# Q/K/V preparation spread over more stages, with shared-tag tiles and one issue chain for the Pool engine's work

A Trainium2 kernel in Tile, reviewed for correctness before it was run.

## The reference

~~~python
import numpy as np
import jax
import jax.numpy as jnp
def _softmax(x, axis=-1):
    return jax.nn.softmax(x, axis=axis)
def _gelu(x):
    return jax.nn.gelu(x, approximate=True)
def _silu(x):
    return jax.nn.silu(x)
def _sigmoid(x):
    return jax.nn.sigmoid(x)
def _layernorm(x, axis=-1, eps=1e-05):
    m = jnp.mean(x, axis=axis, keepdims=True)
    v = jnp.var(x, axis=axis, keepdims=True)
    return (x - m) / jnp.sqrt(v + eps)
def _scatter_add(tgt, idx, src, axis=0):
    return tgt.at[idx].add(src)
def _segment_sum(src, seg, n):
    return jax.ops.segment_sum(src, seg, n)
kernel_name = 'mk_prb_d1_jaxref_r8_c9dc63'
def setup_inputs(seed: int=0):
    np.random.seed(seed)
    _w = jnp.asarray
    def _L0_attn_setup():
        import jax, jax.numpy as jnp
        import numpy as np
        HEADS = 16
        SCALE = 8.0
        EPS = 1e-12
        def _l2norm(t):
            n = jnp.sqrt(jnp.sum(t * t, axis=-1, keepdims=True))
            return t / jnp.maximum(n, EPS)
        key = jax.random.key(seed)
        k0, k1, k2, k3, k4 = jax.random.split(key, 5)
        b, n, d = (1, 512, 128)
        w_scale = 1.0 / np.sqrt(d)
        return {'x': jax.random.normal(k0, (b, n, d), dtype=jnp.float32), 'Wq': jax.random.normal(k1, (d, d), dtype=jnp.float32) * w_scale, 'Wk': jax.random.normal(k2, (d, d), dtype=jnp.float32) * w_scale, 'Wv': jax.random.normal(k3, (d, d), dtype=jnp.float32) * w_scale, 'Wo': jax.random.normal(k4, (d, d), dtype=jnp.float32) * w_scale}
    _L0_attn_in = _L0_attn_setup()
    def _L0_ffn_setup():
        import jax, jax.numpy as jnp
        import numpy as np
        B, S, H, M, E, K = (4, 256, 128, 512, 8, 2)
        key = jax.random.key(seed)
        ks = jax.random.split(key, 6)
        x = jax.random.normal(ks[0], (B, S, H), dtype=jnp.float32)
        Wr = jax.random.normal(ks[1], (E, H), dtype=jnp.float32) * (1.0 / np.sqrt(H))
        W1 = jax.random.normal(ks[2], (E, M, H), dtype=jnp.float32) * np.sqrt(2.0 / (H + M))
        b1 = jax.random.normal(ks[3], (E, M), dtype=jnp.float32) * 1e-06
        W2 = jax.random.normal(ks[4], (E, H, M), dtype=jnp.float32) * np.sqrt(2.0 / (H + M))
        b2 = jax.random.normal(ks[5], (E, H), dtype=jnp.float32) * 1e-06
        return {'x': x, 'Wr': Wr, 'W1': W1, 'b1': b1, 'W2': W2, 'b2': b2}
    _L0_ffn_in = _L0_ffn_setup()
    _d = {'L0_attn_x': _L0_attn_in['x'], 'L0_attn_Wq': _L0_attn_in['Wq'], 'L0_attn_Wk': _L0_attn_in['Wk'], 'L0_attn_Wv': _L0_attn_in['Wv'], 'L0_attn_Wo': _L0_attn_in['Wo'], 'L0_ffn_Wr': _L0_ffn_in['Wr'], 'L0_ffn_W1': _L0_ffn_in['W1'], 'L0_ffn_b1': _L0_ffn_in['b1'], 'L0_ffn_W2': _L0_ffn_in['W2'], 'L0_ffn_b2': _L0_ffn_in['b2']}
    _x0 = _d['L0_attn_x']
    _d['L0_attn_x'] = jax.random.normal(jax.random.fold_in(jax.random.key(seed), 1), (16, 512, 128), dtype=_x0.dtype)
    del _x0
    return _d
def reference(L0_attn_x, L0_attn_Wq, L0_attn_Wk, L0_attn_Wv, L0_attn_Wo, L0_ffn_Wr, L0_ffn_W1, L0_ffn_b1, L0_ffn_W2, L0_ffn_b2):
    def _L0_attn_ref(x, Wq, Wk, Wv, Wo):
        import jax, jax.numpy as jnp
        import numpy as np
        HEADS = 16
        SCALE = 8.0
        EPS = 1e-12
        def _l2norm(t):
            n = jnp.sqrt(jnp.sum(t * t, axis=-1, keepdims=True))
            return t / jnp.maximum(n, EPS)
        b, n, d = x.shape
        h = HEADS
        dh = d // h
        def proj(W):
            y = jnp.einsum('bnd,df->bnf', x, W)
            return y.reshape(b, n, h, dh).transpose(0, 2, 1, 3)
        q, k, v = (proj(Wq), proj(Wk), proj(Wv))
        q = _l2norm(q)
        k = _l2norm(k)
        sim = jnp.einsum('bhid,bhjd->bhij', q, k) * SCALE
        mask_value = -jnp.finfo(sim.dtype).max
        causal = jnp.triu(jnp.ones((n, n), dtype=bool), 1)
        sim = jnp.where(causal, mask_value, sim)
        attn = jax.nn.softmax(sim, axis=-1)
        o = jnp.einsum('bhij,bhjd->bhid', attn, v)
        o = o.transpose(0, 2, 1, 3).reshape(b, n, d)
        return jnp.einsum('bnf,fd->bnd', o, Wo)
    def _L0_ffn_ref(x, Wr, W1, b1, W2, b2):
        import jax, jax.numpy as jnp
        import numpy as np
        B, S, H, M, E, K = (4, 256, 128, 512, 8, 2)
        logits = jnp.einsum('bsh,eh->bse', x, Wr)
        probs = jax.nn.softmax(logits, axis=-1)
        top_v, top_i = jax.lax.top_k(probs, K)
        top_v = top_v / jnp.sum(top_v, axis=-1, keepdims=True)
        out = jnp.zeros_like(x)
        for e in range(E):
            w_e = jnp.sum(jnp.where(top_i == e, top_v, 0.0), axis=-1)
            h = jnp.einsum('bsh,mh->bsm', x, W1[e]) + b1[e]
            h = jax.nn.gelu(h, approximate=False)
            y = jnp.einsum('bsm,hm->bsh', h, W2[e]) + b2[e]
            out = out + y * w_e[..., None]
        return out
    x = L0_attn_x
    xn = _layernorm(x, axis=-1)
    x = x + _L0_attn_ref(xn, L0_attn_Wq, L0_attn_Wk, L0_attn_Wv, L0_attn_Wo) + _L0_ffn_ref(xn, L0_ffn_Wr, L0_ffn_W1, L0_ffn_b1, L0_ffn_W2, L0_ffn_b2)
    return x
_drawn_inputs = setup_inputs
def setup_inputs(seed=0):
    import zlib
    import numpy as np
    out = dict(_drawn_inputs(seed))
    spreads = {}
    factors = {}
    for name, (base, spread) in spreads.items():
        noise = np.random.default_rng([zlib.crc32(name.encode()), seed]).standard_normal(out[name].shape)
        drawn = base * np.exp(spread * noise) if base else spread * noise
        out[name] = jnp.asarray(drawn.astype(out[name].dtype))
    for name, factor in factors.items():
        out[name] = (out[name] * factor).astype(out[name].dtype)
    return out
~~~

## The kernel before

This version passed the check below.

~~~python
from contextlib import ExitStack
import concourse.bass as bass
import concourse.tile as tile
from concourse import mybir
from concourse.bass import ts
from concourse.masks import make_identity
from concourse._compat import with_exitstack
F32 = mybir.dt.float32
I32 = mybir.dt.int32
AF = mybir.ActivationFunctionType
ALU = mybir.AluOpType
AX = mybir.AxisListType
PSUM = bass.MemoryType.PSUM
HEADS = 16
SCALE = 8.0
L2_EPS = 1e-12
LN_EPS = 1e-5
@with_exitstack
def attention_moe_kernel(
    ctx: ExitStack,
    tc: tile.TileContext,
    x: bass.AP,
    wq: bass.AP,
    wk: bass.AP,
    wv: bass.AP,
    wo: bass.AP,
    wrT: bass.AP,
    w1T: bass.AP,
    b1T: bass.AP,
    w2T: bass.AP,
    b2: bass.AP,
    out: bass.AP,
):
    nc = tc.nc
    B, S, D = x.shape
    E = wrT.shape[1]
    M = w1T.shape[2]
    P = 128
    NC = S // P
    NM = M // P
    DH = D // HEADS
    VW = 12
    TB = 32
    NQKV = 3 * D
    NG = 4
    GB = 4
    LAG = 2
    PAIR = 5
    PER = NG // 2 * PAIR
    T = B * S
    NT = B * NC
    BT = 2 * P
    NB = 2 * T // BT + E - 1
    NR = 3
    NFILL = -(-NB * BT // (P * NR))
    SLOTS = NFILL * P * NR
    ROW = D + 2
    FIRST = B - 3
    const = ctx.enter_context(tc.tile_pool(name="const", bufs=1))
    keep = ctx.enter_context(tc.tile_pool(name="keep", bufs=1))
    x_sb = []
    def load_x(b):
        t = keep.tile([P, NC, D], F32, tag=f"x{b}", name=f"x{b}")
        nc.sync.dma_start(t, x[b].rearrange("(c p) d -> p c d", p=P))
        x_sb.append(t)
    wall = const.tile([P, NQKV], F32, name="wall")
    wr_sb = const.tile([P, 32], F32, name="wr_sb")
    wo_sb = const.tile([P, D], F32, name="wo_sb")
    b1_sb = const.tile([P, E, NM], F32, name="b1_sb")
    nc.vector.memset(wr_sb, 0.0)
    nc.scalar.dma_start(wr_sb[:, :E], wrT)
    for n, w in enumerate((wq, wk, wv)):
        nc.scalar.dma_start(wall[:, n * D : (n + 1) * D], w)
    nc.scalar.dma_start(wo_sb, wo)
    nc.scalar.dma_start(b1_sb, b1T)
    for b in range(B):
        load_x(b)
    dram = ctx.enter_context(
        tc.tile_pool(name="dram", bufs=1, space=bass.MemoryType.DRAM)
    )
    slots = dram.tile([SLOTS, ROW], F32, name="slots")
    results = dram.tile([2 * T, D], F32, name="results")
    ident = const.tile([P, P], F32, name="ident")
    make_identity(nc, ident)
    hm4 = const.tile([P, NG, P // (NG * DH)], F32, name="hm4")
    nc.gpsimd.memset(hm4, 1.0)
    for sign, base in ((1, 0), (-1, DH - 1)):
        nc.gpsimd.affine_select(
            out=hm4,
            in_=hm4,
            compare_op=ALU.is_ge,
            fill=0.0,
            base=base,
            pattern=[[-sign * DH, NG], [-sign * NG * DH, P // (NG * DH)]],
            channel_multiplier=sign,
        )
    hmask = const.tile([P, NG], F32, name="hmask")
    nc.vector.tensor_reduce(hmask, hm4, AX.X, ALU.add)
    causal = const.tile([P, P], F32, name="causal")
    nc.gpsimd.memset(causal, 1.0)
    nc.gpsimd.affine_select(
        out=causal, in_=causal, compare_op=ALU.is_ge, fill=0.0, base=0,
        pattern=[[1, P]], channel_multiplier=-1,
    )
    tri = const.tile([P, E, E], F32, name="tri")
    nc.gpsimd.memset(tri, 1.0)
    nc.gpsimd.affine_select(
        out=tri,
        in_=tri,
        compare_op=ALU.is_gt,
        fill=0.0,
        base=0,
        pattern=[[1, E], [-1, E]],
        channel_multiplier=0,
    )
    xnT2 = [
        keep.tile([P, 2, S], F32, tag=f"xnT{b}", name=f"xnT{b}") for b in range(0, B, 2)
    ]
    xnT = [xnT2[b // 2][:, b % 2] for b in range(B)]
    wsel = keep.tile([P, 2, NT], F32, name="wsel")
    pos = keep.tile([P, 2, NT], I32, name="pos")
    bexp = keep.tile([P, NB], F32, name="bexp")
    bexp_i = keep.tile([P, NB], I32, name="bexp_i")
    bias1 = keep.tile([P, NB, NM], F32, name="bias1")
    pool = lambda name, bufs, **kw: ctx.enter_context(
        tc.tile_pool(name=name, bufs=bufs, **kw)
    )
    p1 = pool("p1", 1)
    p2 = pool("p2", 2)
    sm = pool("sm", 2)
    exp_p = pool("exp_p", 8)
    ps_sim = pool("ps_sim", 3, space=PSUM)
    ps_av = pool("ps_av", 1, space=PSUM)
    ps_m = pool("ps_m", 1, space=PSUM)
    av = ps_av.tile([P, S], F32, name="av")
    nc.vector.memset(av, 0.0)
    def misc(name):
        return ps_m.tile([P, 512], F32, tag="misc", name=name)
    vaugs = [
        p1.tile([P, NC, HEADS, VW], F32, tag=f"vaug{n}", name=f"vaug{n}") for n in range(2)
    ]
    rctx = ExitStack()
    rs = rctx.enter_context(tc.tile_pool(name="rs", bufs=1))
    rows_all = rs.tile([P, NT, ROW], F32, name="rows")
    rows = [rows_all[:, b * NC : (b + 1) * NC] for b in range(B)]
    lg = rs.tile([P, NT, E], F32, name="lg")
    sels = [rs.tile([P, NT, E], F32, tag=f"sel{k}", name=f"sel{k}") for k in range(2)]
    st = rs.tile([P, NT, 6], F32, name="st")
    rstd = rs.tile([P, NT], F32, name="rstd")
    shift = rs.tile([P, NT], F32, name="shift")
    ones = rs.tile([P, P], F32, name="ones")
    upper = rs.tile([P, P], F32, name="upper")
    count_up = rs.tile([P, NB], I32, name="count_up")
    iota_b = rs.tile([P, NB], F32, name="iota_b")
    steps_bt = rs.tile([P, T // BT], F32, name="steps_bt")
    back_e = rs.tile([P, E], F32, name="back_e")
    def scratch(name, n):
        return rs.tile([P, NB * E], F32, tag="scratch", name=name, bufs=2)[:, :n]
    def stats(b):
        for c in range(NC):
            nc.vector.bn_stats(st[:, b * NC + c], x_sb[b][:, c])
    def scales(b0, b1):
        cols = slice(b0 * NC, b1 * NC)
        n = (b1 - b0) * NC
        dif = sm.tile([P, n], F32, tag="dif", name=f"dif{b0}")
        var = sm.tile([P, n], F32, tag="var", name=f"var{b0}")
        even, odd = st[:, cols, 1], st[:, cols, 4]
        nc.vector.tensor_sub(dif, even, odd)
        nc.vector.tensor_mul(var, dif, dif)
        nc.vector.scalar_tensor_tensor(
            var, var, D / 4.0, st[:, cols, 2], ALU.mult, ALU.add
        )
        nc.vector.tensor_add(var, var, st[:, cols, 5])
        nc.vector.tensor_scalar(var, var, 1.0 / D, LN_EPS, ALU.mult, ALU.add)
        nc.scalar.activation(var, var, AF.Sqrt)
        nc.vector.reciprocal(rstd[:, cols], var)
        nc.vector.tensor_add(dif, even, odd)
        nc.vector.scalar_tensor_tensor(
            shift[:, cols], dif, -0.5, rstd[:, cols], ALU.mult, ALU.mult
        )
    def normalise(b):
        half = ps_sim.tile([P, 2, S], F32, tag="sim", name=f"xnt{b}")
        for n in range(2):
            for c in range(NC):
                i = (b + n) * NC + c
                nc.scalar.activation(
                    rows[b + n][:, c, :D], x_sb[b + n][:, c], AF.Identity,
                    bias=shift[:, i : i + 1], scale=rstd[:, i : i + 1],
                )
            for c in range(NC):
                nc.tensor.transpose(half[:, n, ts(c, P)], rows[b + n][:, c, :D], ident)
            if n or not b:
                to = xnT2[b // 2] if b else xnT[n]
                (nc.vector.tensor_copy if b % 4 else nc.scalar.copy)(
                    to, half if b else half[:, n]
                )
    def logits(b0):
        lt = misc(f"lt{b0}")
        for g in range(GB):
            nc.tensor.matmul(
                lt[32 * g : 32 * g + 32], wr_sb, xnT[b0 + g], start=True, stop=True
            )
        ltT = scratch(f"ltT{b0}", S)
        nc.vector.tensor_copy(ltT, lt)
        pt = misc(f"lg{b0}")
        for c in range(NC):
            nc.tensor.transpose(pt[:, ts(c, P)], ltT[:, ts(c, P)], ident)
        nc.vector.tensor_copy(
            lg[:, b0 * NC : (b0 + GB) * NC].rearrange("p (g c) e -> p c g e", g=GB),
            pt.rearrange("p (c g w) -> p c g w", g=GB, w=32)[:, :, :, :E],
        )
    def route():
        three = [P, NT, E]
        wide = lambda t: t.unsqueeze(2).to_broadcast(three)
        tops = [rs.tile([P, NT], F32, name=f"mx{k}") for k in range(2)]
        at = rs.tile([P, NT], F32, name="at")
        have = {}
        def per_expert(name):
            return scratch(name, NT * E).rearrange("p (n e) -> p n e", e=E)
        def best(k):
            seen = have["rest"] if k else lg
            nc.vector.tensor_reduce(tops[k], seen, AX.X, ALU.max)
            val = have["val"] = per_expert(f"val{k}")
            nc.vector.tensor_tensor(val, seen, wide(tops[k]), ALU.is_equal)
        def pick(k):
            val = have["val"]
            nc.vector.tensor_mul(val, val, back_e.unsqueeze(1).to_broadcast(three))
            nc.vector.tensor_reduce(at, val, AX.X, ALU.max)
        def mark(k):
            nc.vector.tensor_tensor(sels[k], have["val"], wide(at), ALU.is_equal)
            if not k:
                nc.vector.tensor_scalar(
                    rows_all[:, :, D + 1], at, -1.0, float(E), ALU.mult, ALU.add
                )
                rest = have["rest"] = per_expert("rest")
                nc.vector.scalar_tensor_tensor(
                    rest, sels[0], -3.0e38, lg, ALU.mult, ALU.add
                )
        def weights():
            pr = have["pr"] = per_expert("pr")
            nc.vector.tensor_sub(pr, lg, wide(tops[0]))
            nc.scalar.activation(pr, pr, AF.Exp)
            for k in range(2):
                nc.vector.tensor_sub(wsel[:, k], tops[k], tops[0])
            nc.scalar.activation(wsel, wsel, AF.Exp)
        def shares():
            sums = rs.tile([P, NT], F32, name="sums")
            each = sums.unsqueeze(1).to_broadcast([P, 2, NT])
            nc.vector.tensor_reduce(sums, have["pr"], AX.X, ALU.add)
            nc.vector.reciprocal(sums, sums)
            nc.vector.tensor_mul(wsel, wsel, each)
            nc.vector.tensor_add(sums, wsel[:, 0], wsel[:, 1])
            nc.vector.reciprocal(sums, sums)
            nc.vector.tensor_mul(wsel, wsel, each)
        picks = [lambda f=f, k=k: f(k) for k in range(2) for f in (best, pick, mark)]
        return picks, [weights, shares]
    def place():
        have = {}
        def per_expert(name, n=NT):
            return scratch(name, n * E).rearrange("p (n e) -> p n e", e=E)
        def new(name, shape):
            return rs.tile(shape, F32, tag=name, name=name)
        def count():
            both = have["both"] = per_expert("both")
            nc.vector.tensor_add(both, sels[0], sels[1])
            have["half"] = ps_sim.tile([P, 2, S], F32, tag="sim", name="before")
            cnt = have["cnt"] = new("cnt", [NT, E])
            for e in range(E):
                nc.tensor.matmul(
                    have["half"][:NT, 1, e : e + 1], both[:, :, e], ones[:, 0:1],
                    start=True, stop=True,
                )
            nc.vector.tensor_copy(cnt, have["half"][:NT, 1, :E])
        def before():
            cnt = have["cnt"]
            early = per_expert("early")[:NT]
            nc.vector.tensor_mul(
                early,
                cnt.unsqueeze(1).to_broadcast([NT, NT, E]),
                upper[:NT, :NT].unsqueeze(2).to_broadcast([NT, NT, E]),
            )
            total = misc("total")
            nc.tensor.matmul(total[:, :E], ones[:NT], cnt, start=True, stop=True)
            out = have["half"][:, 0].rearrange("p (n e) -> p n e", e=E)
            nc.tensor.matmul(out, upper, have["both"], start=True, stop=False)
            nc.tensor.matmul(out, ones[:NT], early, start=False, stop=True)
            tot = have["tot"] = new("tot", [P, E])
            nc.vector.tensor_copy(tot, total[:, :E])
        def starts():
            many = T // BT
            more = scratch("more", E * many).rearrange("p (e n) -> p e n", n=many)
            nblk, start, end = (new(n, [P, E]) for n in ("nblk", "start", "end"))
            nc.vector.tensor_tensor(
                more,
                have["tot"].unsqueeze(2).to_broadcast([P, E, many]),
                steps_bt.unsqueeze(1).to_broadcast([P, E, many]),
                ALU.is_gt,
            )
            nc.vector.tensor_reduce(nblk, more, AX.X, ALU.add)
            sq = new("sq", [P, E, E])
            nc.vector.tensor_mul(sq, tri, nblk.unsqueeze(1).to_broadcast([P, E, E]))
            nc.vector.tensor_reduce(start, sq, AX.X, ALU.add)
            nc.vector.tensor_add(end, start, nblk)
            nc.vector.tensor_single_scalar(start, start, float(BT), ALU.mult)
            have.update(start=start, end=end)
        def slot():
            have["slot"] = per_expert("slot")
            nc.vector.tensor_add(
                have["slot"],
                have["half"][:, 0].rearrange("p (n e) -> p n e", e=E),
                have["start"].unsqueeze(1).to_broadcast([P, NT, E]),
            )
        def choose(k):
            mine = per_expert(f"mine{k}")
            at = new("slot_k", [P, NT])
            nc.vector.tensor_mul(mine, have["slot"], sels[k])
            nc.vector.tensor_reduce(at, mine, AX.X, ALU.add)
            nc.vector.tensor_copy(pos[:, k], at)
            if k:
                sends.extend(
                    lambda k=k, i=i: send(k, i) for i in range(NT) for k in range(2)
                )
        def owners():
            past = per_expert("past", NB)
            nc.vector.tensor_tensor(
                past,
                iota_b.unsqueeze(2).to_broadcast([P, NB, E]),
                have["end"].unsqueeze(1).to_broadcast([P, NB, E]),
                ALU.is_ge,
            )
            nc.vector.tensor_reduce(bexp, past, AX.X, ALU.add)
            nc.vector.tensor_scalar_min(bexp, bexp, float(E - 1))
            nc.vector.tensor_copy(bexp_i, bexp)
        def bias(m):
            if not m:
                have["own"] = per_expert("own", NB)
                nc.vector.tensor_tensor(
                    have["own"],
                    bexp.unsqueeze(2).to_broadcast([P, NB, E]),
                    iota_b[:, :E].unsqueeze(1).to_broadcast([P, NB, E]),
                    ALU.is_equal,
                )
            part_m = per_expert(f"part_m{m}", NB)
            nc.vector.tensor_mul(
                part_m, have["own"],
                b1_sb[:, :, m].unsqueeze(1).to_broadcast([P, NB, E]),
            )
            nc.vector.tensor_reduce(bias1[:, :, m], part_m, AX.X, ALU.add)
        return [count, before, starts, slot, lambda: choose(0), lambda: choose(1)], [
            owners
        ] + [lambda m=m: bias(m) for m in range(NM)]
    selects, sends = [], []
    def send(k, i):
        with tc.issue_after(selects[-1].ins):
            dma = nc.gpsimd.indirect_dma_start(
                slots[:, :],
                bass.IndirectOffsetOnAxis(ap=pos[:, k, i : i + 1], axis=0),
                rows[i // NC][:, i % NC],
                None,
            )
        apart(dma, "sent")
    def apart(ins, group):
        tc.declare_no_dep(ins.ins, group=group, reason="rows of their own")
        tc.add_to_no_dep_group(group, ins.ins)
    W1, W2, W3 = P, 2 * P, 3 * P
    stages, sums_of = [], []
    for r in range(0, NG, 2):
        stages += [
            ((r, 0, 0),), ((r, 1, 0), (r, 3, W3)), ((r, 2, 0), (r + 1, 2, W2)),
            ((r + 1, 0, 0),), ((r + 1, 1, 0), (r + 1, 3, W3)),
        ]
        n = len(stages) - PAIR
        sums_of += [
            ((n, 0),), ((n + 1, 0), (n + 1, 1)), ((n + 2, 0),),
            ((n + 3, 0), (n + 2, 1)), ((n + 4, 0), (n + 4, 1)),
        ]
    live, plan = {}, {}
    PROJ = (-17, -13, -11, -9)
    def at_stage(t, step):
        plan.setdefault(t, []).append(step)
    def prep(b):
        t0 = PER * b
        s = live[b] = {}
        vaug = s["vaug"] = vaugs[b % 2]
        def proj(c):
            if not c:
                s["qkv"] = p2.tile([P, NC, NQKV], F32, tag="qkv", name=f"qkv{b}")
            pp = misc(f"proj{b}_{c}")
            for g in range(NG):
                at = slice(32 * g, 32 * g + 32)
                nc.tensor.matmul(
                    pp[at, :NQKV], xnT[b][:, ts(NG * c + g, 32)], wall,
                    start=True, stop=True,
                )
            nc.scalar.copy(s["qkv"][:, c], pp[:, :NQKV])
        heads = lambda t: t.rearrange("p c (h d) -> p c h d", d=DH)
        def squares():
            qkn = s["qkn"] = p1.tile([P, NC, 2 * D], F32, tag="qkn", name=f"qkn{b}")
            qk = s["qkv"][:, :, : 2 * D]
            nc.gpsimd.tensor_mul(qkn, qk, qk)
        def values():
            nc.gpsimd.tensor_copy(
                vaug[:, :, :, 0:DH], heads(s["qkv"][:, :, 2 * D : 3 * D])
            )
        n = NC * 2 * HEADS
        def sums():
            s["ss"] = sm.tile([P, n], F32, tag="ss", name=f"ss{b}", bufs=1)
            nc.vector.tensor_reduce(
                s["ss"].rearrange("p (c h) -> p c h", c=NC), heads(s["qkn"]), AX.X, ALU.add
            )
        def root_start():
            ss = s["ss"]
            y = s["rn"] = sm.tile([P, n], F32, tag="rn", name=f"rn{b}", bufs=1)
            nc.vector.tensor_scalar_max(ss, ss, L2_EPS * L2_EPS)
            nc.vector.tensor_scalar(
                y.bitcast(I32), ss.bitcast(I32), -0.5, float(0x5F3759DF),
                ALU.mult, ALU.add,
            )
            nc.vector.tensor_single_scalar(ss, ss, -0.5, ALU.mult)
        def root_step():
            ss, y = s["ss"], s["rn"]
            t = sm.tile([P, n], F32, tag="t", name=f"t{b}")
            nc.vector.tensor_mul(t, y, y)
            nc.vector.tensor_mul(t, t, ss)
            nc.vector.scalar_tensor_tensor(y, t, 1.5, y, ALU.add, ALU.mult)
        def scale():
            nc.vector.tensor_mul(
                heads(s["qkn"]),
                heads(s["qkv"][:, :, : 2 * D]),
                s["rn"].rearrange("p (c h) -> p c h", c=NC).unsqueeze(3).to_broadcast(
                    [P, NC, 2 * HEADS, DH]
                ),
            )
        def turn_q():
            pt = misc(f"qt{b}")
            for c in range(NC):
                nc.tensor.transpose(pt[:, ts(c, P)], s["qkn"][:, c, :D], ident)
            s["qT"] = p2.tile([P, S], F32, tag="qT", name=f"qT{b}")
            nc.vector.tensor_copy(s["qT"], pt)
        def turn_k():
            pt = misc(f"kt{b}")
            for c in range(NC):
                nc.tensor.transpose(pt[:, ts(c, P)], s["qkn"][:, c, D:], ident)
            kT = s["kT"] = p2.tile([P, NG, S], F32, tag="kT", name=f"kT{b}")
            for r in range(NG):
                if r < NG // 2:
                    nc.scalar.activation(
                        kT[:, r], pt, AF.Copy, scale=hmask[:, r : r + 1]
                    )
                else:
                    nc.vector.tensor_scalar_mul(kT[:, r], pt, hmask[:, r : r + 1])
        for c, t in enumerate(PROJ):
            at_stage(t0 + t, lambda c=c: proj(c))
        for t, step in (
            (-9, squares), (-8, values), (-8, sums), (-7, root_start), (-7, root_step),
            (-6, root_step), (-6, root_step), (-5, scale), (-4, turn_q), (-2, turn_k),
        ):
            at_stage(t0 + t, step)
    def scores(b, n):
        s = live[b]
        halves = [
            ps_sim.tile([P, 2, S], F32, tag="sim", name=f"sim{b}_{n}_{h}")
            for h in range(2)
        ]
        for r, j, col in stages[n]:
            for g in range(NG):
                group = slice(32 * g, 32 * g + 32)
                nc.tensor.matmul(
                    halves[g // 2][:, g % 2, col : col + (NC - j) * P],
                    s["kT"][group, r, ts(j, P)],
                    s["qT"][group, j * P :],
                    start=True,
                    stop=True,
                )
        exps = s[n] = []
        cols = [col for _, _, col in stages[n]]
        step = (cols[-1] - cols[0] or S) // P
        for h, half in enumerate(halves):
            ex = exp_p.tile([P, 2, S], F32, tag="ex", name=f"ex{b}_{n}_{h}")
            nc.scalar.activation(ex, half, AF.Exp, scale=SCALE)
            exps.append(ex)
        diags = [
            ex.rearrange("p h (j q) -> p h j q", q=P)[:, :, ::step] for ex in exps
        ]
        if n % PAIR in (1, 4):
            masks.append(diags)
        else:
            for diag in diags:
                one = len(cols) == 1
                if one:
                    diag = diag[:, :, 0]
                selects.append(nc.gpsimd.affine_select(
                    out=diag, in_=diag, compare_op=ALU.is_ge, fill=0.0, base=0,
                    pattern=[[0, 2], [1, P]] if one else [[0, 2], [0, 2], [1, P]],
                    channel_multiplier=-1,
                ))
    def mask(diags):
        for diag in diags:
            nc.vector.tensor_mul(
                diag, diag, causal.unsqueeze(1).unsqueeze(1).to_broadcast([P, 2, 2, P])
            )
    def weigh(b, n):
        s = live[b]
        last = n % PAIR in (2, 4)
        for i, (m, part) in enumerate(sums_of[n]):
            r, j, col = stages[m][part]
            for g in range(NG):
                nc.tensor.matmul(
                    av[32 * g : 32 * g + VW, j * P :],
                    s["vaug"][:, j, NG * g + r],
                    s[m][g // 2][:, g % 2, col : col + (NC - j) * P],
                    start=(j == 0),
                    stop=last and i == len(sums_of[n]) - 1,
                )
        if last:
            if not r:
                s["mid"] = p1.tile([P, NG, S], F32, tag="mid", name=f"mid{b}")
            nc.vector.transpose(s["mid"][:, r], av)
    NB32 = S // TB
    def finish(b):
        t0 = PER * b + PER + LAG
        s = live[b]
        cols = lambda t: t.rearrange("p r (c v) -> p r c v", v=TB)
        def divide():
            s["den"] = sm.tile([P, NG, NB32], F32, tag="den", name=f"den{b}", bufs=1)
            nc.vector.reciprocal(s["den"], cols(s["mid"])[:, :, :, DH])
        def product():
            s["o"] = p1.tile([P, NB32, NG, DH], F32, tag="o", name=f"o{b}")
            nc.vector.tensor_mul(
                s["o"],
                cols(s["mid"])[:, :, :, :DH].rearrange("p r c d -> p c r d"),
                s["den"].rearrange("p r c -> p c r").unsqueeze(3).to_broadcast(
                    [P, NB32, NG, DH]
                ),
            )
        def turn():
            s["oT"] = p1.tile([P, S], F32, tag="oT", name=f"oT{b}")
            nc.vector.transpose(s["oT"], s["o"].rearrange("p c r d -> p (c r d)"))
        def wout():
            po = misc(f"po{b}")
            for c in range(NC):
                nc.tensor.matmul(
                    po[:, ts(c, P)], s["oT"][:, ts(c, P)], wo_sb, start=True, stop=True
                )
            xb = x_sb[b].rearrange("p c d -> p (c d)")
            nc.vector.tensor_add(xb, po, xb)
            del live[b]
        for n, step in enumerate((divide, product, turn, wout)):
            at_stage(t0 - 1 + n, step)
        if b >= FIRST:
            late.append((t0 + 3, lambda: combine(b)))
    ep, late = {}, []
    def fetch(i):
        e = nc.sync.value_load(bexp_i[0:1, i : i + 1], min_val=0, max_val=E - 1)
        xg = ep["w_p"].tile([P, 2, ROW], F32, tag="xg", name=f"xg{i}")
        w1 = ep["w_p"].tile([P, M], F32, tag="w1", name=f"w1_{i}")
        w2 = ep["w_p"].tile([P, NM, D], F32, tag="w2", name=f"w2_{i}")
        bb = ep["w_p"].tile([P, D], F32, tag="bb", name=f"bb{i}")
        nc.sync.dma_start(
            xg, slots[i * BT : (i + 1) * BT].rearrange("(c p) w -> p c w", p=P)
        )
        nc.sync.dma_start(w1, w1T[:, bass.ds(e, 1)].rearrange("p a m -> p (a m)"))
        nc.sync.dma_start(w2, w2T[:, bass.ds(e, 1)].rearrange("p a m d -> p (a m) d"))
        nc.sync.dma_start(bb, b2[bass.ds(e, 1)].to_broadcast([P, D]))
        return dict(xg=xg, w1=w1, w2=w2, bb=bb)
    def turn_rows(i, s):
        pt = misc(f"xgt{i}")
        for c in range(2):
            nc.tensor.transpose(pt[:, ts(c, P)], s["xg"][:, c, :D], ident)
        s["xgT"] = ep["g_p"].tile([P, BT], F32, tag="xgT", name=f"xgT{i}")
        nc.vector.tensor_copy(s["xgT"], pt[:, :BT])
        s["to"] = ep["y_p"].tile([P, 2], I32, tag="to", name=f"to{i}")
        nc.vector.scalar_tensor_tensor(
            s["to"], s["xg"][:, :, D + 1], bexp[:, i : i + 1], s["xg"][:, :, D],
            ALU.not_equal, ALU.add,
        )
    def hidden(i, s):
        half = ps_sim.tile([P, 2, S], F32, tag="sim", name=f"ph{i}")
        ph = half.rearrange("p a (b s) -> p (a b) s", s=BT)
        for m in range(NM):
            nc.tensor.matmul(ph[:, m], s["w1"][:, ts(m, P)], s["xgT"], start=True, stop=True)
        s["gT"] = ep["g_p"].tile([P, NM, BT], F32, tag="gT", name=f"gT{i}")
        for m in range(NM):
            nc.scalar.activation(
                s["gT"][:, m], ph[:, m], AF.Gelu, bias=bias1[:, i, m : m + 1]
            )
    def mix(i, s):
        py = av.rearrange("p (c d) -> p c d", d=D)
        for c in range(2):
            for m in range(NM):
                nc.tensor.matmul(
                    py[:, c], s["gT"][:, m, ts(c, P)], s["w2"][:, m],
                    start=(m == 0), stop=(m == NM - 1),
                )
        y = ep["y_p"].tile([P, 2, D], F32, tag="y", name=f"y{i}")
        nc.vector.tensor_add(
            y, py[:, :2], s["bb"].unsqueeze(1).to_broadcast([P, 2, D])
        )
        for c in range(2):
            apart(
                nc.gpsimd.indirect_dma_start(
                    results[:, :],
                    bass.IndirectOffsetOnAxis(ap=s["to"][:, c : c + 1], axis=0),
                    y[:, c],
                    None,
                    bounds_check=2 * T - 1,
                    oob_is_err=False,
                ),
                "results",
            )
    def experts():
        for name, bufs in (("w_p", 3), ("g_p", 2), ("y_p", 6)):
            ep[name] = ctx.enter_context(tc.tile_pool(name=name, bufs=bufs))
        got = [fetch(0), fetch(1)]
        turn_rows(0, got[0])
        for i in range(NB):
            if i + 2 < NB:
                got.append(fetch(i + 2))
            hidden(i, got[i])
            if i + 1 < NB:
                turn_rows(i + 1, got[i + 1])
            if pending:
                weigh(*pending.pop(0))
            elif i:
                mix(i - 1, got[i - 1])
                got[i - 1] = None
            if i == LAG - 1:
                for n in range(LAG - 1):
                    mix(n, got[n])
        mix(NB - 1, got[NB - 1])
        late.extend((0, lambda n=n: combine(n)) for n in range(FIRST))
    brought = {}
    def bring(b):
        yt = ep["g_p"].tile([P, NC, 2, D], F32, tag="yt", name=f"yt{b}")
        nc.sync.dma_start(
            yt,
            results[2 * S * b : 2 * S * (b + 1)].rearrange(
                "(c p k) d -> p c k d", p=P, k=2
            ),
        )
        brought[b] = yt
    def combine(b):
        if not brought:
            bring(b)
        if b + 1 < B:
            bring(b + 1)
        yt = brought.pop(b)
        cols = slice(b * NC, (b + 1) * NC)
        nc.vector.tensor_mul(
            yt,
            yt,
            wsel[:, :, cols].rearrange("p k c -> p c k").unsqueeze(3).to_broadcast(
                [P, NC, 2, D]
            ),
        )
        for k in range(2):
            (nc.vector if b == B - 1 else nc.gpsimd).tensor_add(
                x_sb[b], x_sb[b], yt[:, :, k]
            )
        nc.sync.dma_start(out[b].rearrange("(c p) d -> p c d", p=P), x_sb[b])
    ctx.enter_context(
        tc.manual_schedule(engines={mybir.EngineType.PE, mybir.EngineType.SP})
    )
    nc.gpsimd.memset(ones, 1.0)
    nc.gpsimd.affine_select(
        out=upper, in_=ones, compare_op=ALU.is_gt, fill=0.0, base=0,
        pattern=[[1, P]], channel_multiplier=-1,
    )
    def counting(out, n, first, step, per_partition):
        nc.gpsimd.iota(
            count_up[:, :n], pattern=[[step, n]], base=first,
            channel_multiplier=per_partition,
        )
        nc.vector.tensor_copy(out, count_up[:, :n])
    fill = scratch("fill", NR * ROW).rearrange("p (r w) -> p r w", w=ROW)
    nc.gpsimd.memset(fill, 0.0)
    nc.gpsimd.memset(fill[:, :, D : D + 1], float(2 * T))
    for k in range(NFILL):
        nc.sync.dma_start(
            slots[k * P * NR : (k + 1) * P * NR].rearrange("(p r) w -> p r w", r=NR),
            fill,
        )
    for t in vaugs:
        nc.gpsimd.memset(t, 0.0)
        nc.gpsimd.memset(t[:, :, :, DH : DH + 1], 1.0)
    for b in range(2):
        prep(b)
    def early(t):
        for step in plan.pop(t, []):
            step()
    stats(0)
    scales(0, 1)
    stats(1)
    scales(1, 2)
    normalise(0)
    for t in range(-17, -9):
        early(t)
    for b in range(2, B, 2):
        stats(b)
        stats(b + 1)
        scales(b, b + 2)
        normalise(b)
        if b == 2:
            for t in range(-9, -3):
                early(t)
        if b == 6:
            logits(0)
            for t in range(-3, -1):
                early(t)
        if b % GB == 2 and b > 6:
            logits(b - 2)
    early(-1)
    counting(rows_all[:, :, D], NT, 0, 2 * P, 2)
    counting(iota_b, NB, 0, 1, 0)
    counting(steps_bt, T // BT, 0, BT, 0)
    counting(back_e, E, E, -1, 0)
    logits(4)
    (picks, later), (places, after) = route(), place()
    router = picks + places
    later += after
    pending, masks = [], []
    ctx.enter_context(
        tc.manual_schedule(
            engines={mybir.EngineType.DVE, mybir.EngineType.Activation}
        )
    )
    def stage(t, b, n):
        due_masks = masks[:]
        del masks[:]
        if b is not None:
            scores(b, n)
            pending.append((b, n))
            for _ in range(2 if t % PAIR == 1 else 1):
                if sends:
                    sends.pop(0)()
        for diags in due_masks:
            mask(diags)
        if b is None or len(pending) > LAG:
            weigh(*pending.pop(0))
        due(t)
    def due(t):
        for step in plan.pop(t, []):
            step()
        if router:
            router.pop(0)()
        elif later and not t % 3:
            later.pop(0)()
        if late and late[0][0] <= t and t % 2:
            late.pop(0)[1]()
    for b in range(B):
        if b + 2 < B:
            prep(b + 2)
        finish(b)
        if b == FIRST:
            while sends:
                sends.pop(0)()
            rctx.close()
            for diags in masks:
                mask(diags)
            del masks[:]
            experts()
            late.sort(key=lambda x: x[0])
        for n in range(PER):
            stage(PER * b + n, b, n)
    t = PER * B
    while pending:
        stage(t, None, None)
        t += 1
    while plan or late:
        due(t)
        t += 1
def kernel(**inputs):
    import numpy as np
    import concourse.bacc as bacc
    from concourse.bass_utils import run_bass_kernel_spmd
    P = 128
    w1 = np.asarray(inputs["L0_ffn_W1"])
    w2 = np.asarray(inputs["L0_ffn_W2"])
    b1 = np.asarray(inputs["L0_ffn_b1"])
    E, M, D = w1.shape
    laid_out = {
        "x": inputs["L0_attn_x"],
        "wq": inputs["L0_attn_Wq"],
        "wk": inputs["L0_attn_Wk"],
        "wv": inputs["L0_attn_Wv"],
        "wo": inputs["L0_attn_Wo"],
        "wrT": np.asarray(inputs["L0_ffn_Wr"]).T,
        "w1T": w1.transpose(2, 0, 1),
        "b1T": b1.reshape(E, M // P, P).transpose(2, 0, 1),
        "w2T": w2.reshape(E, D, M // P, P).transpose(3, 0, 2, 1),
        "b2": inputs["L0_ffn_b2"],
    }
    nc = bacc.Bacc("TRN2", target_bir_lowering=False, num_devices=1)
    arrays, args = {}, []
    for name, a in laid_out.items():
        a = np.ascontiguousarray(a)
        arrays[f"in_{name}_dram"] = a
        args.append(
            nc.dram_tensor(
                f"in_{name}_dram", a.shape, mybir.dt.from_np(a.dtype), kind="ExternalInput"
            ).ap()
        )
    shape = np.asarray(inputs["L0_attn_x"]).shape
    args.append(nc.dram_tensor("out_0_dram", shape, F32, kind="ExternalOutput").ap())
    with tile.TileContext(nc) as tc:
        attention_moe_kernel(tc, *args)
    r = run_bass_kernel_spmd(nc, [arrays], core_ids=[0])
    return r.results[0]["out_0_dram"]
~~~

## The change

The change breaks the attention preparation of each batch into smaller pieces, so that no stage carries a long burst on one engine. The projection becomes one full-width matmul per chunk. Squares run per chunk soon after their projection, value copies run two chunks at a time, and the masked K copies are built one head group at a time from an SBUF copy. Pool's squares, value copies, causal selects and slot scatters are tied into one program-order chain through `on_pool`, so the scheduler cannot let a late piece overtake an urgent one.

~~~diff
--- before.py
+++ after.py
@@ -348,17 +348,25 @@
             nc.vector.tensor_reduce(bias1[:, :, m], part_m, AX.X, ALU.add)
         return [count, before, starts, slot, lambda: choose(0), lambda: choose(1)], [
             owners
         ] + [lambda m=m: bias(m) for m in range(NM)]
-    selects, sends = [], []
+    sends = []
+    issued = [None]
+    def on_pool(op, *args, **kw):
+        if issued[0] is None:
+            issued[0] = op(*args, **kw)
+        else:
+            with tc.issue_after(issued[0].ins):
+                issued[0] = op(*args, **kw)
+        return issued[0]
     def send(k, i):
-        with tc.issue_after(selects[-1].ins):
-            dma = nc.gpsimd.indirect_dma_start(
-                slots[:, :],
-                bass.IndirectOffsetOnAxis(ap=pos[:, k, i : i + 1], axis=0),
-                rows[i // NC][:, i % NC],
-                None,
-            )
+        dma = on_pool(
+            nc.gpsimd.indirect_dma_start,
+            slots[:, :],
+            bass.IndirectOffsetOnAxis(ap=pos[:, k, i : i + 1], axis=0),
+            rows[i // NC][:, i % NC],
+            None,
+        )
         apart(dma, "sent")
     def apart(ins, group):
         tc.declare_no_dep(ins.ins, group=group, reason="rows of their own")
         tc.add_to_no_dep_group(group, ins.ins)
@@ -374,9 +382,9 @@
             ((n, 0),), ((n + 1, 0), (n + 1, 1)), ((n + 2, 0),),
             ((n + 3, 0), (n + 2, 1)), ((n + 4, 0), (n + 4, 1)),
         ]
     live, plan = {}, {}
-    PROJ = (-17, -13, -11, -9)
+    PROJ = (-18, -17, -13, -11)
     def at_stage(t, step):
         plan.setdefault(t, []).append(step)
     def prep(b):
         t0 = PER * b
@@ -385,23 +393,23 @@
         def proj(c):
             if not c:
                 s["qkv"] = p2.tile([P, NC, NQKV], F32, tag="qkv", name=f"qkv{b}")
             pp = misc(f"proj{b}_{c}")
-            for g in range(NG):
-                at = slice(32 * g, 32 * g + 32)
-                nc.tensor.matmul(
-                    pp[at, :NQKV], xnT[b][:, ts(NG * c + g, 32)], wall,
-                    start=True, stop=True,
-                )
+            nc.tensor.matmul(
+                pp[:, :NQKV], xnT[b][:, ts(c, P)], wall, start=True, stop=True
+            )
             nc.scalar.copy(s["qkv"][:, c], pp[:, :NQKV])
         heads = lambda t: t.rearrange("p c (h d) -> p c h d", d=DH)
-        def squares():
-            qkn = s["qkn"] = p1.tile([P, NC, 2 * D], F32, tag="qkn", name=f"qkn{b}")
-            qk = s["qkv"][:, :, : 2 * D]
-            nc.gpsimd.tensor_mul(qkn, qk, qk)
-        def values():
-            nc.gpsimd.tensor_copy(
-                vaug[:, :, :, 0:DH], heads(s["qkv"][:, :, 2 * D : 3 * D])
+        def squares(c):
+            if not c:
+                s["qkn"] = p1.tile([P, NC, 2 * D], F32, tag="qkn", name=f"qkn{b}")
+            qk = s["qkv"][:, c, : 2 * D]
+            on_pool(nc.gpsimd.tensor_mul, s["qkn"][:, c], qk, qk)
+        def values(c):
+            on_pool(
+                nc.gpsimd.tensor_copy,
+                vaug[:, c : c + 2, :, 0:DH],
+                heads(s["qkv"][:, c : c + 2, 2 * D : 3 * D]),
             )
         n = NC * 2 * HEADS
         def sums():
             s["ss"] = sm.tile([P, n], F32, tag="ss", name=f"ss{b}", bufs=1)
@@ -440,21 +448,22 @@
         def turn_k():
             pt = misc(f"kt{b}")
             for c in range(NC):
                 nc.tensor.transpose(pt[:, ts(c, P)], s["qkn"][:, c, D:], ident)
-            kT = s["kT"] = p2.tile([P, NG, S], F32, tag="kT", name=f"kT{b}")
-            for r in range(NG):
-                if r < NG // 2:
-                    nc.scalar.activation(
-                        kT[:, r], pt, AF.Copy, scale=hmask[:, r : r + 1]
-                    )
-                else:
-                    nc.vector.tensor_scalar_mul(kT[:, r], pt, hmask[:, r : r + 1])
+            s["kr"] = p1.tile([P, S], F32, tag="turned", name=f"kr{b}")
+            nc.vector.tensor_copy(s["kr"], pt)
+        def alone(r):
+            if not r:
+                s["kT"] = p2.tile([P, NG, S], F32, tag="kT", name=f"kT{b}")
+            nc.vector.tensor_scalar_mul(s["kT"][:, r], s["kr"], hmask[:, r : r + 1])
         for c, t in enumerate(PROJ):
             at_stage(t0 + t, lambda c=c: proj(c))
+            at_stage(t0 + t + 1, lambda c=c: squares(c))
         for t, step in (
-            (-9, squares), (-8, values), (-8, sums), (-7, root_start), (-7, root_step),
-            (-6, root_step), (-6, root_step), (-5, scale), (-4, turn_q), (-2, turn_k),
+            (-12, lambda: values(0)), (-10, lambda: values(2)), (-9, sums),
+            (-8, root_start), (-8, root_step), (-7, root_step), (-7, root_step),
+            (-6, scale), (-4, turn_q), (-2, turn_k), (-2, lambda: alone(0)),
+            (-1, lambda: alone(1)), (1, lambda: alone(2)), (2, lambda: alone(3)),
         ):
             at_stage(t0 + t, step)
     def scores(b, n):
         s = live[b]
@@ -488,13 +497,14 @@
             for diag in diags:
                 one = len(cols) == 1
                 if one:
                     diag = diag[:, :, 0]
-                selects.append(nc.gpsimd.affine_select(
+                on_pool(
+                    nc.gpsimd.affine_select,
                     out=diag, in_=diag, compare_op=ALU.is_ge, fill=0.0, base=0,
                     pattern=[[0, 2], [1, P]] if one else [[0, 2], [0, 2], [1, P]],
                     channel_multiplier=-1,
-                ))
+                )
     def mask(diags):
         for diag in diags:
             nc.vector.tensor_mul(
                 diag, diag, causal.unsqueeze(1).unsqueeze(1).to_broadcast([P, 2, 2, P])
@@ -533,9 +543,9 @@
                     [P, NB32, NG, DH]
                 ),
             )
         def turn():
-            s["oT"] = p1.tile([P, S], F32, tag="oT", name=f"oT{b}")
+            s["oT"] = p1.tile([P, S], F32, tag="turned", name=f"oT{b}")
             nc.vector.transpose(s["oT"], s["o"].rearrange("p c r d -> p (c r d)"))
         def wout():
             po = misc(f"po{b}")
             for c in range(NC):
@@ -692,9 +702,9 @@
     scales(0, 1)
     stats(1)
     scales(1, 2)
     normalise(0)
-    for t in range(-17, -9):
+    for t in range(-18, -9):
         early(t)
     for b in range(2, B, 2):
         stats(b)
         stats(b + 1)
@@ -727,13 +737,13 @@
     def stage(t, b, n):
         due_masks = masks[:]
         del masks[:]
         if b is not None:
-            scores(b, n)
-            pending.append((b, n))
             for _ in range(2 if t % PAIR == 1 else 1):
                 if sends:
                     sends.pop(0)()
+            scores(b, n)
+            pending.append((b, n))
         for diags in due_masks:
             mask(diags)
         if b is None or len(pending) > LAG:
             weigh(*pending.pop(0))
~~~

## The check

The check is the build for the chip, then a run in the instruction-level simulator with its race detector on. The run must end, and the outputs must be finite and agree with the reference within bounds. The ways it can end:

A. it passes
B. a data race: two accesses to the same memory (SBUF, PSUM or DRAM) that nothing orders, a PSUM bank conflict among them
C. a semaphore race: a wait that different increments can meet, or an increment or clear that is not ordered with a wait and can change what the wait sees
D. deadlock or hang: instructions wait on each other for ever, whether the build finds the cycle, the simulator stops, or the run times out
E. NaN or inf turns up in an output or on the way
F. wrong values: finite, but they differ from the reference by more than the check allows
G. a read of memory that was never written or still holds another tile's data, or an access out of bounds
H. the build refuses the kernel: no space, an operand or instruction that the hardware rules do not allow, or a check of the builder such as low-precision accumulation
I. the chip stops the program with an error

## The review, before the run

With `PER = 10`, batch b has t0 = 10b. `weigh(b, n)` runs at stage 10b+n+2, because `len(pending) > LAG` is first true at the third stage. `due(t)` follows it within the stage.

**1. `qkn` slot (least trusted).** `s["qkn"]` comes from `p1`, with one buffer for tag `"qkn"`.
- Its first write is now `squares(0)` at t0-17: `PROJ[0]` is -18, and `at_stage(t0 + t + 1, ...)` adds one.
- Its last reader is still `turn_k` at t0-2. The lifetime is 15 stages against a period of 10. Before the change it ran from -9 to -2 and fitted.

For batches 1 and 2:
- `squares(0)` of batch 2 is traced at stage 3 and needs the slot of batch 1's `qkn`.
- That slot is released only after batch 1's `turn_k` transposes on PE, at stage 8.
- Stage 5 runs `scores(0, 5)`. Since 5 % `PAIR` is 0, it uses Pool `affine_select`, which `on_pool` places after batch 2's `squares(1)` and so after `squares(0)`.
- `weigh(0, 5)` at stage 7 reads that selected `ex` tile. PE is under `manual_schedule`, so stage 7 precedes stage 8's `turn_k`.

The cycle is: batch 2 `squares(0)` → (slot) batch 1 `turn_k` → (PE order) `weigh(0, 5)` → (data) select(0, 5) → (Pool chain) batch 2 `squares(0)`. Nothing breaks it. The old code left Pool free to run the select first; the chain removes that freedom. The slot scheduler should find this at build.

The prologue does not close this cycle. Batch 1's `squares(0)` at -7 waits for batch 0's `turn_k` at -2, but nothing before that `turn_k` on PE needs a later Pool instruction.

**2. `vaug` reuse.** `vaugs[b % 2]` is shared by b and b+2.
- Batch b+2's `values(0)` now runs at 10b+8 and `values(2)` at 10b+10.
- `weigh(b, 8)` at 10b+10 reads chunk 0, and `weigh(b, 9)` at 10b+11 reads chunks 1 and 3.
- Heads with r = 3 would therefore use V of batch b+2.
- The old -8 placed the copy at 10b+12, one stage after the last read. Tile follows trace order, so this gives ordered, finite, wrong values. It is a second fault, visible only if the build succeeds.

**3. Shared tag `"turned"`.** `kr(b)` lives from 10b-2 to 10b+2, `oT(b-1)` from 10b+3 to 10b+4, and `kr(b+1)` starts at 10b+8. They alternate without overlap. Safe.

**4. `kT`.** Groups 0 and 1 are written at -2 and -1. Groups 2 and 3 are written at +1 and +2, ahead of stage 5, the first use of r = 2, and stage 7, the first use of r = 3. Two buffers suffice. Safe.

**5. `qkv`.** It is written from -18 to -11 and last read at -6, with two buffers. Batch b+2 starts at 10b+2. Safe.

**6. Projection.** K = 128, M = 128 and N = 384 fp32 is 1536 bytes, inside one 2 KiB bank. It has `start=True, stop=True`, and row order equals the old four 32-row pieces. The single `misc` buffer is drained by ACT in trace order. Safe.

**7. Early plan.** `range(-18, -9)`, then -9..-4, -3..-2 and -1 cover every negative stage of batches 0 and 1. Safe.

**8. Sends.** Moving them ahead of `scores` changes only Pool order. `pos` and `rows` stay tracked, and the scatter rows are distinct. Safe.

**9. Numerics, operands and space.** The masked K multiply is unchanged in value, and DVE reads PSUM once into `kr`. No new uninitialised read appears. Sharing `"turned"` adds no SBUF. Safe.

Chances: A 2%, B 1%, C 1%, D 84%, E 1%, F 8%, G 1%, H 1%, I 1%.

Forecast: D.

## The result

The version deadlocked.

~~~text
DeadlockException: Deadlock detected!
Tile qkn2_788 (needed by I-789, InstTensorTensor from kernel.py::359) is waiting for a slot of tag 'qkn' of pool 'p1' (bufs=1); all of that tag's slots are held by qkn1_366.
If the tiles on a line above must be live at the same time, raise bufs= for their tag or give some of them another tag.
  line 815, in kernel: with tile.TileContext(nc) as tc:
~~~

## The repair

A later version passed the same check. Against the failing version:

~~~diff
--- before.py
+++ after.py
@@ -457,11 +457,11 @@
             nc.vector.tensor_scalar_mul(s["kT"][:, r], s["kr"], hmask[:, r : r + 1])
         for c, t in enumerate(PROJ):
             at_stage(t0 + t, lambda c=c: proj(c))
-            at_stage(t0 + t + 1, lambda c=c: squares(c))
+            at_stage(t0 + (-11, -11, -10, -9)[c], lambda c=c: squares(c))
         for t, step in (
-            (-12, lambda: values(0)), (-10, lambda: values(2)), (-9, sums),
-            (-8, root_start), (-8, root_step), (-7, root_step), (-7, root_step),
-            (-6, scale), (-4, turn_q), (-2, turn_k), (-2, lambda: alone(0)),
+            (-8, lambda: values(0)), (-7, lambda: values(2)), (-8, sums),
+            (-7, root_start), (-7, root_step), (-6, root_step), (-6, root_step),
+            (-5, scale), (-4, turn_q), (-2, turn_k), (-2, lambda: alone(0)),
             (-1, lambda: alone(1)), (1, lambda: alone(2)), (2, lambda: alone(3)),
         ):
             at_stage(t0 + t, step)
~~~

## Why

**The fault.** `qkn` has one buffer: `s["qkn"] = p1.tile(..., tag="qkn", ...)` in pool `p1`. The change moves its first write forward and leaves its last read where it was.
- `PROJ[0]` is -18, and `at_stage(t0 + t + 1, lambda c=c: squares(c))` puts `squares(0)` at t0-17.
- `turn_k` stays at t0-2.
- The tile therefore lives 15 stages, while a new batch starts every `PER` = 10. Before the change, the span was -9 to -2.

**Code order.** Take batch 1 (t0 = 10) and batch 2 (t0 = 20).
- The holder, batch 1's `qkn`, is first written at stage -7. Its last reader, `turn_k`, is written at stage 8.
- The waiter, batch 2's `squares(0)`, is written at stage 3, between those two points.

The waiter thus needs a slot that only later code can free. That alone is a delay. It becomes a cycle through two other orders.
- `on_pool` ties each listed Pool instruction behind the previous one. The selects of `scores(0, 5)` are written at stage 5, after batch 2's `squares(0)` and `squares(1)` (stages 3 and 4), so they queue behind the blocked write.
- `weigh(0, 5)` runs at stage 7, since `LAG` is 2. By `sums_of[5]` it reads those selected tiles. PE is under `manual_schedule`, so these matmuls come before the stage 8 transposes of `turn_k`.

Batch 2's `squares(0)` waits for batch 1's `turn_k`. That waits for `weigh(0, 5)`, which waits for the select, which waits for batch 2's `squares(0)`.

The message matches: `qkn2_788` is "waiting for a slot of tag 'qkn' of pool 'p1' (bufs=1)", held by `qkn1_366`. The needing instruction is an `InstTensorTensor`, and `squares` is the only `tensor_mul` passed to `on_pool`. Batch 1 waiting on batch 0 closed no cycle: no PE work before batch 0's `turn_k` at stage -2 needs a Pool instruction chained after batch 1's `squares(0)` at -7.

**The repair.** The line that removes the deadlock is `at_stage(t0 + (-11, -11, -10, -9)[c], lambda c=c: squares(c))`. The tile now lives from -11 to -2, 9 stages against 10. Batch 2's first write falls at stage 9, after batch 1's `turn_k` at stage 8. Every select that PE needs before that `turn_k` is now ahead of the write in the Pool chain. This is a cure, because the lifetime fits again.

Moving `values` from -12 and -10 to -8 and -7 cures a second fault, read from the code, that no run reached. `vaugs[b % 2]` is shared by b and b+2.
- In the failing version, b+2's `values(0)` falls at 10b+8 and `values(2)` at 10b+10.
- `weigh(b, 8)` at 10b+10 still reads chunk 0, and `weigh(b, 9)` at 10b+11 still reads chunks 1 and 3. For b = 12, `experts()` runs both before stage 130, so there only chunks 0 and 1 are overwritten early.

Those reads would take the V of batch b+2 (not run). At -8 and -7 the copies fall at 10b+12 and 10b+13, after the last read.

The one-stage shift of `sums`, the root steps and `scale` follows the later squares. By the code, the deadlock does not depend on it (not run alone).

`PROJ`, `on_pool`, the full-width projection, `kr` and `alone`, the `"turned"` tag and the moved sends all stay in the passing version. None is a fault by itself.

**Not settled.** The message names the slot pair and the waiting instruction but not the rest of the loop, so the links through Pool and PE come from the code. Whether two `qkn` buffers would pass the build is not run. They would leave the `vaug` overwrite in place. Whether the early squares would deadlock without the chain is not run either.

## On a chip

The build refuses the kernel, so no program reaches a chip; this rests on the tool message. By the code the wait is a true cycle between Pool and PE and not a checker's caution, so engines made to follow that order with one `qkn` buffer would stop (not run).

## The review in hindsight

The review was right in letter and in cause. The deciding step was to set the life of `qkn` against the period: "The lifetime is 15 stages against a period of 10." It did not stop at the overlap, which could have been a mere delay, but looked for the work that closes the loop. It found `scores(0, 5)`, whose select sits behind batch 2's `squares(0)` in the `on_pool` chain, and `weigh(0, 5)`, which PE must run before batch 1's `turn_k`. It also explained why batch 0 against batch 1 passes, and the message agrees by naming `qkn2` and `qkn1`.

Its second finding, the early overwrite of `vaug`, is one that the repair also undoes by moving `values`. No run shows that fault by itself. The links through Pool and PE remain a reading of the code, since the message prints the tile pair and the waiting instruction but not the loop.

## What to carry to other kernels

When steps of a pipelined loop are moved to other stages, compute for every tile the distance from its first write to its last read, and compare it with the period times the number of buffers. When instructions of one engine are also chained in program order, place each possible slot wait in that chain and ask whether the reader that frees the slot, or any work its engine must run before that reader, needs anything queued behind the wait. Do the same count for a buffer reused by hand, such as one picked by `b % 2`: no slot wait protects it, so an early write simply comes before the old reads in code order.
